# A change to a kernel

A Trainium2 kernel in Tile. Each change is traced through the code before it is run; then its result is given, and at the end why.

## The reference

~~~python
import numpy as np
import jax
import jax.numpy as jnp
def _softmax(x, axis=-1):
    return jax.nn.softmax(x, axis=axis)
def _gelu(x):
    return jax.nn.gelu(x, approximate=True)
def _silu(x):
    return jax.nn.silu(x)
def _sigmoid(x):
    return jax.nn.sigmoid(x)
def _layernorm(x, axis=-1, eps=1e-05):
    m = jnp.mean(x, axis=axis, keepdims=True)
    v = jnp.var(x, axis=axis, keepdims=True)
    return (x - m) / jnp.sqrt(v + eps)
def _scatter_add(tgt, idx, src, axis=0):
    return tgt.at[idx].add(src)
def _segment_sum(src, seg, n):
    return jax.ops.segment_sum(src, seg, n)
kernel_name = 'mk_prb_d1_jaxref_r4_cf94fd'
def setup_inputs(seed: int=0):
    np.random.seed(seed)
    _w = jnp.asarray
    def _L0_attn_setup():
        import jax, jax.numpy as jnp
        import numpy as np
        N_HEAD = 16
        CHUNK = 128
        def _phi(x):
            return jax.nn.elu(x) + 1.0
        def _causal_linear_attn(qp, kp, v):
            B, H, T, D = qp.shape
            NC = T // CHUNK
            def to_chunks(a):
                return a.reshape(B, H, NC, CHUNK, D).transpose(2, 0, 1, 3, 4)
            qc, kc, vc = (to_chunks(qp), to_chunks(kp), to_chunks(v))
            mask = jnp.tril(jnp.ones((CHUNK, CHUNK), dtype=bool))
            def step(carry, blk):
                S, z = carry
                q_c, k_c, v_c = blk
                scores = jnp.einsum('bhcd,bhkd->bhck', q_c, k_c)
                scores = jnp.where(mask, scores, 0.0)
                num = jnp.einsum('bhck,bhke->bhce', scores, v_c) + jnp.einsum('bhcd,bhde->bhce', q_c, S)
                den = scores.sum(-1) + jnp.einsum('bhcd,bhd->bhc', q_c, z)
                S = S + jnp.einsum('bhkd,bhke->bhde', k_c, v_c)
                z = z + k_c.sum(axis=2)
                return ((S, z), (num, den))
            S0 = jnp.zeros((B, H, D, D), dtype=qp.dtype)
            z0 = jnp.zeros((B, H, D), dtype=qp.dtype)
            _, (num, den) = jax.lax.scan(step, (S0, z0), (qc, kc, vc))
            y = num / (den[..., None] + 1e-06)
            y = y.transpose(1, 2, 0, 3, 4).reshape(B, H, T, D)
            return y
        key = jax.random.key(seed)
        k1, k2, k3 = jax.random.split(key, 3)
        B, T, E = (4, 512, 256)
        x = jax.random.normal(k1, (B, T, E), dtype=jnp.float32)
        w_attn = jax.random.normal(k2, (3 * E, E), dtype=jnp.float32) * 0.02
        w_proj = jax.random.normal(k3, (E, E), dtype=jnp.float32) * 0.02
        return {'x': x, 'w_attn': w_attn, 'w_proj': w_proj}
    _L0_attn_in = _L0_attn_setup()
    def _L0_ffn_setup():
        import jax, jax.numpy as jnp
        import numpy as np
        D_MODEL = 256
        D_FF = 1024
        NUM_EXPERTS = 8
        key = jax.random.key(seed)
        ks = jax.random.split(key, 8)
        scale_in = 1.0 / np.sqrt(D_MODEL)
        scale_ff = 1.0 / np.sqrt(D_FF)
        x = jax.random.normal(ks[0], (4, 512, D_MODEL), dtype=jnp.float32)
        gate_w = jax.random.uniform(ks[1], (NUM_EXPERTS, D_MODEL), jnp.float32, -scale_in, scale_in)
        gate_b = jax.random.uniform(ks[2], (NUM_EXPERTS,), jnp.float32, -scale_in, scale_in)
        expert_bias = jnp.zeros((NUM_EXPERTS,), dtype=jnp.float32)
        w1 = jax.random.uniform(ks[3], (NUM_EXPERTS, D_MODEL, D_FF), jnp.float32, -scale_in, scale_in)
        b1 = jax.random.uniform(ks[4], (NUM_EXPERTS, D_FF), jnp.float32, -scale_in, scale_in)
        w2 = jax.random.uniform(ks[5], (NUM_EXPERTS, D_FF, D_MODEL), jnp.float32, -scale_ff, scale_ff)
        b2 = jax.random.uniform(ks[6], (NUM_EXPERTS, D_MODEL), jnp.float32, -scale_ff, scale_ff)
        return {'x': x, 'gate_w': gate_w, 'gate_b': gate_b, 'expert_bias': expert_bias, 'w1': w1, 'b1': b1, 'w2': w2, 'b2': b2}
    _L0_ffn_in = _L0_ffn_setup()
    _d = {'L0_attn_x': _L0_attn_in['x'], 'L0_attn_w_attn': _L0_attn_in['w_attn'], 'L0_attn_w_proj': _L0_attn_in['w_proj'], 'L0_ffn_gate_w': _L0_ffn_in['gate_w'], 'L0_ffn_gate_b': _L0_ffn_in['gate_b'], 'L0_ffn_expert_bias': _L0_ffn_in['expert_bias'], 'L0_ffn_w1': _L0_ffn_in['w1'], 'L0_ffn_b1': _L0_ffn_in['b1'], 'L0_ffn_w2': _L0_ffn_in['w2'], 'L0_ffn_b2': _L0_ffn_in['b2']}
    _x0 = _d['L0_attn_x']
    _d['L0_attn_x'] = jax.random.normal(jax.random.fold_in(jax.random.key(seed), 1), (4, 1024, 256), dtype=_x0.dtype)
    del _x0
    return _d
def reference(L0_attn_x, L0_attn_w_attn, L0_attn_w_proj, L0_ffn_gate_w, L0_ffn_gate_b, L0_ffn_expert_bias, L0_ffn_w1, L0_ffn_b1, L0_ffn_w2, L0_ffn_b2):
    def _L0_attn_ref(x, w_attn, w_proj):
        import jax, jax.numpy as jnp
        import numpy as np
        N_HEAD = 16
        CHUNK = 128
        def _phi(x):
            return jax.nn.elu(x) + 1.0
        def _causal_linear_attn(qp, kp, v):
            B, H, T, D = qp.shape
            NC = T // CHUNK
            def to_chunks(a):
                return a.reshape(B, H, NC, CHUNK, D).transpose(2, 0, 1, 3, 4)
            qc, kc, vc = (to_chunks(qp), to_chunks(kp), to_chunks(v))
            mask = jnp.tril(jnp.ones((CHUNK, CHUNK), dtype=bool))
            def step(carry, blk):
                S, z = carry
                q_c, k_c, v_c = blk
                scores = jnp.einsum('bhcd,bhkd->bhck', q_c, k_c)
                scores = jnp.where(mask, scores, 0.0)
                num = jnp.einsum('bhck,bhke->bhce', scores, v_c) + jnp.einsum('bhcd,bhde->bhce', q_c, S)
                den = scores.sum(-1) + jnp.einsum('bhcd,bhd->bhc', q_c, z)
                S = S + jnp.einsum('bhkd,bhke->bhde', k_c, v_c)
                z = z + k_c.sum(axis=2)
                return ((S, z), (num, den))
            S0 = jnp.zeros((B, H, D, D), dtype=qp.dtype)
            z0 = jnp.zeros((B, H, D), dtype=qp.dtype)
            _, (num, den) = jax.lax.scan(step, (S0, z0), (qc, kc, vc))
            y = num / (den[..., None] + 1e-06)
            y = y.transpose(1, 2, 0, 3, 4).reshape(B, H, T, D)
            return y
        B, T, E = x.shape
        H = N_HEAD
        D = E // H
        qkv = x @ w_attn.T
        q, k, v = jnp.split(qkv, 3, axis=2)
        def heads(a):
            return a.reshape(B, T, H, D).transpose(0, 2, 1, 3)
        y = _causal_linear_attn(_phi(heads(q)), _phi(heads(k)), heads(v))
        y = y.transpose(0, 2, 1, 3).reshape(B, T, E)
        return y @ w_proj.T
    def _L0_ffn_ref(x, gate_w, gate_b, expert_bias, w1, b1, w2, b2):
        import jax, jax.numpy as jnp
        import numpy as np
        D_MODEL = 256
        D_FF = 1024
        NUM_EXPERTS = 8
        gate_logits = jnp.einsum('bsd,ed->bse', x, gate_w) + gate_b + expert_bias
        top_idx = jnp.argmax(gate_logits, axis=-1)
        out = jnp.zeros_like(x)
        for e in range(NUM_EXPERTS):
            mask = (top_idx == e)[..., None].astype(x.dtype)
            h = jax.nn.relu(jnp.einsum('bsd,df->bsf', x, w1[e]) + b1[e])
            y = jnp.einsum('bsf,fd->bsd', h, w2[e]) + b2[e]
            out = out + mask * y
        return out
    x = L0_attn_x
    xn = _layernorm(x, axis=-1)
    x = x + _L0_attn_ref(xn, L0_attn_w_attn, L0_attn_w_proj) + _L0_ffn_ref(xn, L0_ffn_gate_w, L0_ffn_gate_b, L0_ffn_expert_bias, L0_ffn_w1, L0_ffn_b1, L0_ffn_w2, L0_ffn_b2)
    return x
_drawn_inputs = setup_inputs
def setup_inputs(seed=0):
    import zlib
    import numpy as np
    out = dict(_drawn_inputs(seed))
    spreads = {'L0_ffn_expert_bias': (0.0, 0.1)}
    factors = {'L0_attn_w_attn': 6.716, 'L0_attn_w_proj': 6.563, 'L0_ffn_b1': 3.975, 'L0_ffn_b2': 3.165}
    for name, (base, spread) in spreads.items():
        noise = np.random.default_rng([zlib.crc32(name.encode()), seed]).standard_normal(out[name].shape)
        drawn = base * np.exp(spread * noise) if base else spread * noise
        out[name] = jnp.asarray(drawn.astype(out[name].dtype))
    for name, factor in factors.items():
        out[name] = (out[name] * factor).astype(out[name].dtype)
    return out
~~~

## The kernel

This version passes the check below. Parts that the changes do not touch are left out, as marked.

~~~python
from contextlib import ExitStack
import concourse.bass as bass
import concourse.tile as tile
from concourse import mybir
from concourse.masks import make_identity
from concourse._compat import with_exitstack
F32 = mybir.dt.float32
F16 = mybir.dt.float16
I32 = mybir.dt.int32
AF = mybir.ActivationFunctionType
ALU = mybir.AluOpType
AX = mybir.AxisListType
ET = mybir.EngineType
PSUM = bass.MemoryType.PSUM
DRAM = bass.MemoryType.DRAM
CAP = 6
SX = 2.0 ** 11
SNUM = 2.0 ** -25
ONE = 2.0 ** 10
EPS_LN = 1e-5
EPS_DEN = 1e-6
FLT_EXP = 0x7F800000
PRODUCTS = ((0, 0), (0, 1), (1, 0))
# ... lines 24 to 38 left out
):
    nc = tc.nc
    B, T, D = x.shape
    E, _, FF = w1.shape
    P = 128
    N = B * T
    NT = N // P
    TB = T // P
    KD = D // P
    KF = FF // P
    NP = D // 32
    BLK = 2 * P
    NJ = E * CAP
    xf = x.rearrange("b t d -> (b t) d")
    of = out.rearrange("b t d -> (b t) d")
    cp = ctx.enter_context(tc.tile_pool(name="const", bufs=1))
    dp = ctx.enter_context(tc.tile_pool(name="dram", bufs=1, space=DRAM))
    pstack = ctx.enter_context(ExitStack())
    ps = pstack.enter_context(tc.tile_pool(name="ps", bufs=1, space=PSUM))
    def psum(tag, name, dt=F32):
        return ps.tile([P, 512 if dt == F32 else 1024], dt, tag=tag, name=name, bufs={"B": 2}.get(tag, 1))
    idf = cp.tile([P, P], F32, name="idf")
    make_identity(nc, idf)
    idh = cp.tile([P, P], F16, name="idh")
    nc.vector.tensor_copy(idh, idf)
    ones = cp.tile([P, P], F32, name="ones")
    nc.vector.memset(ones, 1.0)
    onesh = cp.tile([P, P], F16, name="onesh")
    nc.vector.memset(onesh, 1.0)
    trih = cp.tile([P, P], F16, name="trih")
    nc.gpsimd.affine_select(trih, onesh, [[1, P]], ALU.is_gt, 0.0, base=0, channel_multiplier=-1)
    cmask = cp.tile([P, NP, 64], F32, name="cmask")
# ... lines 71 to 76 left out
    smask = cp.tile([P, 2, NP, 17], F32, name="smask")
# ... lines 78 to 84 left out
    mhalf = cp.tile([P, 8], F32, name="mhalf")
    nc.vector.memset(mhalf, -0.5)
    def pow2_rsqrt(dst, src, n, pool, nm):
        r = pool.tile([P, n], F32, name=f"p2r_{nm}")
        nc.gpsimd.tensor_tensor(r, src, mhalf[:, 0:n], ALU.pow)
        nc.vector.tensor_scalar(dst.bitcast(I32), r.bitcast(I32), FLT_EXP, None, ALU.bitwise_and)
    wqk = [cp.tile([P, KD, 3, 2, P], F16, name=f"wqkv{h}") for h in range(2)]
    wpj = [cp.tile([P, 2, D], F16, name=f"wpj{h}") for h in range(2)]
    wga = [cp.tile([P, KD, E], F16, name=f"wga{h}") for h in range(2)]
    scl = cp.tile([P, 8], F32, name="scl")
    cqk = cp.tile([P, 2], F32, name="cqk")
    sqk = cp.tile([P, 2], F32, name="sqk")
    cpj = cp.tile([P, 1], F32, name="cpj")
    cga = cp.tile([P, 1], F32, name="cga")
    epsd = cp.tile([P, 1], F32, name="epsd")
    gbt = cp.tile([P, E], F32, name="gbt")
    with tc.tile_pool(name="winit", bufs=1) as wi:
        wr = wi.tile([P, 6, D], F32, name="wr")
        nc.scalar.dma_start(wr, w_attn.rearrange("(c p) i -> p c i", p=P))
        wpr = wi.tile([P, 2, D], F32, name="wpr")
        nc.scalar.dma_start(wpr, w_proj.rearrange("(c p) i -> p c i", p=P))
        wgr = wi.tile([E, D], F32, name="wgr")
        nc.scalar.dma_start(wgr, gate_w)
        gb1 = wi.tile([P, E], F32, name="gb1")
# ... lines 109 to 111 left out
        rn = wi.tile([P, 9], F32, name="rn")
        nc.vector.memset(rn, 0.0)
        junk = wi.tile([P, D], F32, name="junk")
# ... lines 115 to 119 left out
        rm = wi.tile([P, 5], F32, name="rm")
        nc.vector.tensor_reduce(rm[:, 0:4], rn[:, 0:8].rearrange("p (a b) -> p a b", b=2), AX.X, ALU.max)
        nc.vector.tensor_copy(rm[:, 4:5], rn[:, 8:9])
        ra = wi.tile([P, 8], F32, name="ra")
# ... lines 124 to 127 left out
        pw = wi.tile([P, 8], F32, name="pw")
        pow2_rsqrt(pw, ra, 8, wi, "att")
        nc.vector.tensor_scalar(scl[:, 0:5], pw[:, 0:5], 2.0 ** 15, None, ALU.mult)
        ci = wi.tile([P, 5], F32, name="ci")
# ... lines 132 to 137 left out
        def split(pt, shp, hi, lo, col):
            nc.scalar.activation(hi, shp(pt), AF.Copy, scale=scl[:, col : col + 1])
            t = wi.tile([P, D], F32, name="wsp", bufs=2)
            nc.vector.tensor_scalar(t, pt, scl[:, col : col + 1], None, ALU.mult)
            nc.vector.tensor_tensor(lo, shp(t), hi, ALU.subtract)
# ... lines 143 to 154 left out
        wpp = wi.tile([P, 2, 2, P], F32, name="wpp")
# ... lines 156 to 168 left out
        split2 = wi.tile([P, KD * E], F32, name="wsg")
        nc.vector.tensor_scalar(split2, pt, scl[:, 4:5], None, ALU.mult)
        nc.vector.tensor_copy(wga[0].rearrange("p k e -> p (k e)"), split2)
        nc.vector.tensor_tensor(
            wga[1].rearrange("p k e -> p (k e)"), split2, wga[0].rearrange("p k e -> p (k e)"), ALU.subtract
        )
    xres = cp.tile([P, NT, D], F32, name="xres")
    NR = 16
    xT = cp.tile([P, 2 * KD, NR * P], F16, name="xT")
    def ring(t, n=1):
        return slice((t % NR) * P, (t % NR) * P + n * P)
    xn_d = dp.tile([N, 2 * D], F16, name="xn_d")
    lgs = cp.tile([P, NT, E], F32, name="lgs")
    ec = ctx.enter_context(tc.tile_pool(name="ec", bufs=1))
    wps = [ctx.enter_context(tc.tile_pool(name="ewa", bufs=1))]
    sp = ctx.enter_context(tc.tile_pool(name="est", bufs=3))
    lctx = ctx.enter_context(ExitStack())
    lp = lctx.enter_context(tc.tile_pool(name="ln", bufs=3))
    XL = 4
    def load_x(g):
        nc.sync.dma_start(
            xres[:, g * XL : (g + 1) * XL, :], xf[g * XL * P : (g + 1) * XL * P, :].rearrange("(t p) d -> p t d", p=P)
        )
    def ln_stats(t0, n):
        st = lp.tile([P, n, 6], F32, name="st")
        mv = lp.tile([P, n, 2], F32, name="mv")
        for j in range(n):
            nc.vector.bn_stats(st[:, j, :], xres[:, t0 + j, :])
            nc.vector.bn_aggr(mv[:, j, :], st[:, j, :])
        ve = lp.tile([P, n], F32, name="ve")
        nc.vector.tensor_scalar(ve, mv[:, :, 1], EPS_LN, None, ALU.add)
        r0 = lp.tile([P, n], F32, name="r0")
        nc.gpsimd.tensor_tensor(r0, ve, mhalf[:, :n], ALU.pow)
        q0 = lp.tile([P, n], F32, name="q0")
        nc.vector.tensor_tensor(q0, r0, r0, ALU.mult)
        nc.vector.tensor_tensor(q0, q0, ve, ALU.mult)
        nc.vector.tensor_scalar(q0, q0, -0.5 * SX, 1.5 * SX, ALU.mult, ALU.add)
        rs = lp.tile([P, n], F32, name="rs")
        nc.vector.tensor_tensor(rs, r0, q0, ALU.mult)
        return mv, rs
    def ln_tile(t, mu, rs):
        xs = lp.tile([P, D], F32, name="xs")
        nc.vector.tensor_scalar(xs, xres[:, t, :], mu, rs, ALU.subtract, ALU.mult)
        xh = lp.tile([P, 2, D], F16, name="xh")
        nc.gpsimd.tensor_scalar(xh[:, 0, :], xs, 1.0, 0.0, ALU.mult, ALU.add)
        nc.vector.tensor_tensor(xh[:, 1, :], xs, xh[:, 0, :], ALU.subtract)
        nc.sync.dma_start(xn_d[t * P : (t + 1) * P, :], xh.rearrange("p h d -> p (h d)"))
        pt = psum("K", f"ptx{t}", F16)[:, : 4 * P].rearrange("p (c t) -> p c t", c=4)
        for c in range(4):
            nc.tensor.transpose(pt[:, c, :], xh[:, c // 2, (c % 2) * P : (c % 2 + 1) * P], idh)
        nc.scalar.copy(xT[:, :, ring(t)], pt)
    def gate_tile(t):
        lg = psum("T", f"lg{t}")[:, :E]
        i = 0
        for hx, hw in PRODUCTS:
            for k in range(KD):
                nc.tensor.matmul(
                    lg, xT[:, 2 * hx + k, ring(t)], wga[hw][:, k, :], start=(i == 0), stop=(i == 5)
                )
                i += 1
        nc.vector.scalar_tensor_tensor(lgs[:, t, :], lg, cga, gbt, ALU.mult, ALU.add)
    def ln_gen():
        for g in range(NT // 4):
            mv, rs = ln_stats(4 * g, 4)
            for j in range(4):
                ln_tile(4 * g + j, mv[:, j, 0:1], rs[:, j : j + 1])
                if 4 * g + j >= 1:
                    gate_tile(4 * g + j - 1)
                yield
        gate_tile(NT - 1)
        yield
    gidx = cp.tile([P, NJ], I32, name="gidx")
    sidx = cp.tile([P, NJ], I32, name="sidx")
    cnt = cp.tile([P, E], I32, name="cnt")
    def route_gen(rp):
        iot = rp.tile([P, P], F32, name="iot")
        nc.gpsimd.iota(iot, [[1, P]], base=0, channel_multiplier=0, allow_small_or_imprecise_dtypes=True)
        pid1 = rp.tile([P, 1], F32, name="pid1")
        nc.gpsimd.iota(pid1, [[0, 1]], base=1, channel_multiplier=1, allow_small_or_imprecise_dtypes=True)
        tid = rp.tile([P, NT], F32, name="tid")
        nc.gpsimd.iota(tid, [[1, NT]], base=0, channel_multiplier=0, allow_small_or_imprecise_dtypes=True)
        rev = rp.tile([P, NT, E], F32, name="rev")
        nc.gpsimd.iota(rev, [[0, NT], [-1, E]], base=E, channel_multiplier=0, allow_small_or_imprecise_dtypes=True)
        yield
        mx = rp.tile([P, NT], F32, name="mx")
        nc.vector.tensor_reduce(mx, lgs, AX.X, ALU.max)
        eq = rp.tile([P, NT, E], F32, name="eq")
        nc.vector.tensor_tensor(eq, lgs, mx.unsqueeze(2).to_broadcast((P, NT, E)), ALU.is_equal)
        yield
        nc.vector.tensor_tensor(eq, eq, rev, ALU.mult)
        fm = rp.tile([P, NT], F32, name="fm")
        nc.vector.tensor_reduce(fm, eq, AX.X, ALU.max)
        oh = rp.tile([P, NT, E], F16, name="oh")
        nc.vector.tensor_tensor(oh, rev, fm.unsqueeze(2).to_broadcast((P, NT, E)), ALU.is_equal)
        yield
        ohf = oh.rearrange("p t e -> p (t e)")
        prk = psum("T", "prk")[:, : NT * E]
        nc.tensor.matmul(prk, trih, ohf, start=True, stop=True)
        rk = rp.tile([P, NT, E], F32, name="rk")
# ... lines 268 to 270 left out
        ca = rp.tile([P, NT, E], F32, name="ca")
        nc.vector.tensor_copy(ca, pct.rearrange("p (t e) -> p t e", e=E))
        yield
        src = ca
        step = 1
        while step < NT:
            dst = rp.tile([P, NT, E], F32, name="scan", bufs=2)
# ... lines 278 to 287 left out
        rank = rp.tile([P, NT], F32, name="rank")
        nc.vector.tensor_reduce(rank, rk, AX.X, ALU.add)
        yield
        ri = rp.tile([P, NT], I32, name="ri")
        nc.vector.tensor_copy(ri, rank)
        rq = rp.tile([P, NT], I32, name="rq")
        nc.vector.tensor_scalar(rq, ri, 7, None, ALU.logical_shift_right)
        qf = rp.tile([P, NT], F32, name="qf")
        nc.vector.tensor_copy(qf, rq)
        rl = rp.tile([P, NT], F32, name="rl")
        nc.vector.scalar_tensor_tensor(rl, qf, -128.0, rank, ALU.mult, ALU.add)
        yield
        jt = rp.tile([P, NT], F32, name="jt")
        nc.vector.tensor_scalar(jt, fm, -float(CAP), float(E * CAP), ALU.mult, ALU.add)
        nc.vector.tensor_tensor(jt, jt, qf, ALU.add)
        big = rp.tile([P, NT], F32, name="big")
# ... lines 304 to 306 left out
        pf = rp.tile([P, 2 * NJ], F32, name="pf")
        CH = 8
        for c in range(0, NT, CH):
            cc = slice(c, c + CH)
            bt = rp.tile([P, CH, 2, NJ], F16, name="bt", bufs=2)
            at = rp.tile([P, CH, P], F16, name="at", bufs=2)
# ... lines 313 to 336 left out
        tk = rp.tile([P, NJ], F32, name="tk")
        nc.vector.scalar_tensor_tensor(tk, pf[:, NJ:], 128.0, pf[:, :NJ], ALU.mult, ALU.add)
        g0 = rp.tile([P, NJ], F32, name="g0")
# ... lines 340 to 346 left out
    b1t = ec.tile([P, E, KF], F32, name="b1t")
    nsq = ec.tile([P, E, 8], F32, name="nsq")
    ecs = ec.tile([P, E, 8], F32, name="ecs")
    bst = ec.tile([P, E, KF], F32, name="bst")
    WC = KD * FF
    WQ = WC // 2
    experts = {}
    def bias_gen():
        b1r = ec.tile([KF * E, P], F32, name="b1r")
        nc.scalar.dma_start(b1r, b1.rearrange("e (c f) -> (e c) f", f=P))
        nc.gpsimd.memset(nsq, 0.0)
        yield
        pb = psum("T", "pb")[:, : E * KF]
        nc.tensor.transpose(pb, b1r, idf[: KF * E, : KF * E])
        nc.vector.tensor_copy(b1t.rearrange("p e c -> p (e c)"), pb)
        yield
    def expert_gen(e):
        wp = wps[e % len(wps)]
        wh = wp.tile([P, 2 * WC], F16, name="wh")
        wl = wp.tile([P, 2 * WC], F16, name="wl")
        junk = ec.tile([P, WQ], F16, name="junke")
        sc = ecs[:, e, 0:3]
        s12 = ec.tile([P, 2], F32, name=f"s12_{e}")
        nc.scalar.activation(junk[:, :KF], b1t[:, e, :], AF.Square, scale=0.125, accum_out=nsq[:, e, 4:5])
        for m in range(2):
            quarters = []
            for i in range(2 * m, 2 * m + 2):
                wq = sp.tile([P, WQ], F32, name="wq")
# ... lines 375 to 382 left out
                quarters.append(wq)
            yield
            for i in range(2):
                nc.scalar.activation(junk, quarters[i], AF.Square, accum_out=nsq[:, e, 2 * m + i : 2 * m + i + 1])
                yield
            n2 = ec.tile([P, 1], F32, name=f"n2_{e}_{m}")
            nc.vector.tensor_tensor(n2, nsq[:, e, 2 * m : 2 * m + 1], nsq[:, e, 2 * m + 1 : 2 * m + 2], ALU.add)
            if m == 0:
                nc.vector.tensor_tensor(n2, n2, nsq[:, e, 4:5], ALU.add)
            pn = psum("T", f"pn{e}_{m}")[:, 0:1]
            nc.tensor.matmul(pn, ones, n2, start=True, stop=True)
            n3 = ec.tile([P, 1], F32, name=f"n3_{e}_{m}")
            nc.vector.tensor_scalar(n3, pn, 1e-30, None, ALU.add)
            yield
            pow2_rsqrt(s12[:, m : m + 1], n3, 1, ec, f"e{e}_{m}")
            nc.vector.tensor_scalar(sc[:, m : m + 1], s12[:, m : m + 1], 2.0 ** 14, None, ALU.mult)
            if m == 0:
                nc.vector.tensor_scalar(bst[:, e, :], b1t[:, e, :], s12[:, 0:1], 2.0 ** 10, ALU.mult, ALU.mult)
            else:
                nc.vector.scalar_tensor_tensor(sc[:, 2:3], s12[:, 0:1], 2.0 ** 24, s12[:, 1:2], ALU.mult, ALU.mult)
                nc.vector.reciprocal(sc[:, 2:3], sc[:, 2:3])
            yield
            for i in range(2):
                qs_ = slice((2 * m + i) * WQ, (2 * m + i + 1) * WQ)
                col = sc[:, m : m + 1]
                nc.scalar.activation(wh[:, qs_], quarters[i], AF.Copy, scale=col)
                nc.vector.scalar_tensor_tensor(wl[:, qs_], quarters[i], col, wh[:, qs_], ALU.mult, ALU.subtract)
                yield
        experts[e] = dict(
            w1=[w[:, :WC].rearrange("p (k f) -> p k f", k=KD) for w in (wh, wl)],
            w2=[w[:, WC:].rearrange("p (k d) -> p k d", k=KF) for w in (wh, wl)],
# ... lines 414 to 416 left out
    fp = actx.enter_context(tc.tile_pool(name="attf", bufs=2))
    hp = actx.enter_context(tc.tile_pool(name="atth", bufs=2))
    yp = actx.enter_context(tc.tile_pool(name="atty", bufs=2))
    one = actx.enter_context(tc.tile_pool(name="atto", bufs=1))
    NST = 2
    qst = [one.tile([112, NP, BLK], F16, name=f"qst{i}") for i in range(NST)]
    kst = [one.tile([112, 2, NP, BLK], F16, name=f"kst{i}") for i in range(NST)]
    NV = 4
    vts = [[one.tile([P, 2, 2 * NP, 17], F16, name=f"v{i}_{h}") for h in range(2)] for i in range(NV)]
    for i in range(NST):
        nc.gpsimd.memset(qst[i], 0.0)
        nc.gpsimd.memset(kst[i], 0.0)
    for i in range(NV):
        for h in range(2):
            nc.gpsimd.memset(vts[i][h], 0.0)
        nc.gpsimd.memset(vts[i][0][0:64, 0, :, 16:17], ONE)
        nc.gpsimd.memset(vts[i][0][64:128, 1, :, 16:17], ONE)
    SW = 2 * NP * 17
    SH = NP * 17
    hls, kts, ahs, snap, pys, yhs, yTs, pSs = {}, {}, {}, {}, {}, {}, {}, {}
    def qk_part(g, t3):
        if t3 == 0:
            hls[g] = hp.tile([P, 2, 2, 2, BLK], F16, name="hl", bufs=4)
        hl = hls[g]
        tok = ring(2 * g, 2)
        pq = psum("A", f"pq{g}_{t3}").rearrange("p (o t) -> p o t", o=2)
        for o in range(2):
            i = 0
            for hw, hx in PRODUCTS:
                for k in range(KD):
                    nc.tensor.matmul(
                        pq[:, o, :], wqk[hw][:, k, t3, o, :], xT[:, 2 * hx + k, tok], start=(i == 0), stop=(i == 5)
                    )
                    i += 1
        ex = fp.tile([P, 2, BLK], F32, name="ex")
        nc.scalar.activation(ex, pq, AF.Exp, scale=cqk[:, t3 : t3 + 1])
        nc.gpsimd.tensor_scalar(ex, ex, 1.0, -1.0, ALU.min, ALU.add)
        nc.vector.scalar_tensor_tensor(ex, pq, cqk[:, t3 : t3 + 1], ex, ALU.mult, ALU.max)
        ff = fp.tile([P, 2, BLK], F32, name="ff")
        nc.scalar.activation(ff, ex, AF.Identity, scale=sqk[:, t3 : t3 + 1], bias=sqk[:, t3 : t3 + 1])
        nc.gpsimd.tensor_scalar(hl[:, 0, :, t3, :], ff, 1.0, 0.0, ALU.mult, ALU.add)
        nc.vector.tensor_tensor(hl[:, 1, :, t3, :], ff, hl[:, 0, :, t3, :], ALU.subtract)
    def stack_part(g):
        hl = hls[g]
        dd = dp.tile([2, 2, 2, P, BLK], F16, name="qk_d", bufs=3)
        nc.sync.dma_start(dd.rearrange("h o s r t -> r (h o s) t"), hl.rearrange("r h o s t -> r (h o s) t"))
        qs, ks = qst[g % NST], kst[g % NST]
        for o in range(2):
            for j in range(3):
                rw = slice(64 * o + 16 * j, 64 * o + 16 * j + 16)
                nc.sync.dma_start(qs[rw], dd[(0, 0, 1)[j], o, 0].rearrange("(p d) t -> d p t", d=16))
                nc.sync.dma_start(ks[rw, o], dd[(0, 1, 0)[j], o, 1].rearrange("(p d) t -> d p t", d=16))
    def v_part(t):
        vt = vts[t % NV]
        pv = psum("V", f"pv{t}")[:, : 2 * P].rearrange("p (c f) -> p c f", c=2)
        for c in range(2):
            r0 = ring(t).start + 64 * c
            cs = slice(r0, r0 + 64)
            for o in range(2):
                i = 0
                for hx, hw in PRODUCTS:
                    for k in range(KD):
                        nc.tensor.matmul(
                            pv[64 * o : 64 * o + 64, c, :], xT[:, 2 * hx + k, cs], wqk[hw][:, k, 2, o, :],
                            start=(i == 0), stop=(i == 5),
                        )
                        i += 1
        for o in range(2):
            rw = slice(64 * o, 64 * o + 64)
            pvo = pv[rw].rearrange("p c (q e) -> p (c q) e", e=16)
            nc.scalar.mul(vt[0][rw, o, :, 0:16], pvo, 2.0 ** -15)
            nc.vector.scalar_tensor_tensor(
                vt[1][rw, o, :, 0:16], pvo, 2.0 ** -15, vt[0][rw, o, :, 0:16], ALU.mult, ALU.subtract
            )
    def ktr_part(t):
        hl, tl = hls[t // 2], t % 2
        pk = psum("K", f"pk{t}", F16)[:, : 4 * P].rearrange("p (h c f) -> p h c f", h=2, c=2)
        for h in range(2):
            for c in range(2):
                for o in range(2):
                    nc.tensor.transpose(
                        pk[64 * o : 64 * o + 64, h, c, :],
                        hl[:, h, o, 1, tl * P + 64 * c : tl * P + 64 * c + 64], idh,
                    )
        kts[t] = yp.tile([P, 2, 2, P], F16, name="kt", bufs=3)
        nc.scalar.copy(kts[t], pk)
    def score_part(t, c):
        g, tl = t // 2, t % 2
        qs, ks = qst[g % NST], kst[g % NST]
        lt = slice(tl * P + 64 * c, tl * P + 64 * c + 64)
        pc = psum("B", f"pc{t}_{c}").rearrange("p (q t) -> p q t", q=NP)
        for q in range(NP):
            for o in range(2):
                nc.tensor.matmul(pc[64 * o : 64 * o + 64, q, :], ks[:, o, q, lt], qs[:, q, lt], start=True, stop=True)
        sc = fp.tile([P, NP, 64], F32, name="sc", bufs=3)
        nc.vector.tensor_tensor(sc, pc, cmask, ALU.mult)
        ah = hp.tile([P, NP, 64], F16, name="ah", bufs=4)
        al = hp.tile([P, NP, 64], F16, name="al", bufs=4)
        nc.scalar.copy(ah, sc)
        nc.gpsimd.tensor_tensor(al, sc, ah, ALU.subtract)
        ahs[t, c] = (ah, al)
    def state_part(t, c):
        ch = 2 * (t % TB) + c
        if ch == 2 * TB - 1:
            return
        if ch == 0:
            pSs[0] = psum("S", f"pS{t}")[:, :SW]
        pS, kt, vt = pSs[0], kts[t], vts[t % NV]
        for i, (hk, hv) in enumerate(PRODUCTS):
            nc.tensor.matmul(
                pS.rearrange("p (o f) -> p o f", o=2), kt[:, hk, c, :],
                vt[hv][:, :, c * NP : (c + 1) * NP, :].rearrange("p o q e -> p o (q e)"),
                start=(ch == 0 and i == 0), stop=(i == 2), skip_group_check=(ch > 0),
            )
        sf = yp.tile([P, SW], F32, name="sf")
        nc.vector.tensor_tensor(sf, pS, smask.rearrange("p o q e -> p (o q e)"), ALU.mult)
        sh = [yp.tile([P, SW], F16, name=f"sh{h}", bufs=4) for h in range(2)]
        nc.scalar.copy(sh[0], sf)
        nc.gpsimd.tensor_tensor(sh[1], sf, sh[0], ALU.subtract)
        snap[t, c] = sh
    def y_part(t, c):
        ch = 2 * (t % TB) + c
        g, tl = t // 2, t % 2
        if c == 0:
            pys[t] = psum("Y", f"py{t}")[:, :SW].rearrange("p (o q e) -> p o q e", o=2, e=17)
        py, hl, vt = pys[t], hls[g], vts[t % NV]
        lt = slice(tl * P + 64 * c, tl * P + 64 * c + 64)
        rw = slice(64 * c, 64 * c + 64)
        first = True
        if ch > 0:
            sh = snap.pop((t, 0) if c == 1 else (t - 1, 1))
            for o in range(2):
                for hq, hs in PRODUCTS:
                    nc.tensor.matmul(
                        py[rw, o].rearrange("p q e -> p (q e)"), hl[:, hq, o, 0, lt],
                        sh[hs][:, o * SH : (o + 1) * SH], start=first, stop=False,
                    )
                    first = False
        aa = ahs.pop((t, c))
        for q in range(NP):
            for i, (ha, hv) in enumerate(PRODUCTS):
                nc.tensor.matmul(
                    py[rw, :, q, :], aa[ha][:, q, :], vt[hv][:, :, c * NP + q, :],
                    start=first, stop=(q == NP - 1 and i == 2),
                )
                first = False
        if c == 0:
            return
        pyf = pys.pop(t).rearrange("p o q e -> p (o q) e")
        dn = yp.tile([P, 2 * NP], F32, name="dn")
        nc.vector.tensor_scalar(dn, pyf[:, :, 16], epsd, 1.0 / ONE, ALU.add, ALU.mult)
        nc.vector.reciprocal(dn, dn)
        yf = yp.tile([P, 2 * NP, 16], F32, name="yf")
        nc.vector.tensor_tensor(yf, pyf[:, :, 0:16], dn.unsqueeze(2).to_broadcast((P, 2 * NP, 16)), ALU.mult)
        yh = yp.tile([P, 2, D], F16, name="yh")
        yff = yf.rearrange("p q e -> p (q e)")
        nc.gpsimd.tensor_scalar(yh[:, 0, :], yff, 1.0, 0.0, ALU.mult, ALU.add)
        nc.vector.tensor_tensor(yh[:, 1, :], yff, yh[:, 0, :], ALU.subtract)
        yhs[t] = yh
    def ytr_part(t):
        yh = yhs.pop(t)
        pt = psum("T", f"pyt{t}", F16)[:, : 4 * P].rearrange("p (c t) -> p c t", c=4)
        for c in range(4):
            nc.tensor.transpose(pt[:, c, :], yh[:, c // 2, (c % 2) * P : (c % 2 + 1) * P], idh)
        yTs[t] = yp.tile([P, 4, P], F16, name="yT")
        nc.scalar.copy(yTs[t], pt)
    def proj_part(t):
        yT = yTs.pop(t)
        po = psum("T", f"po{t}")[:, :D]
        i = 0
        for hy, hw in PRODUCTS:
            for o in range(2):
                nc.tensor.matmul(po, yT[:, 2 * hy + o, :], wpj[hw][:, o, :], start=(i == 0), stop=(i == 5))
                i += 1
        nc.vector.scalar_tensor_tensor(xres[:, t, :], po, cpj, xres[:, t, :], ALU.mult, ALU.add)
    def take(gen, n):
        for _ in range(n):
            if next(gen, "done") == "done":
                return False
        return True
    for g in range(NT // XL):
        load_x(g)
    ln = ln_gen()
    take(ln, 4)
    ln_done = 4
    rctx = ExitStack()
    def later():
        rp = rctx.enter_context(tc.tile_pool(name="rt", bufs=1))
        yield from bias_gen()
        yield from route_gen(rp)
        yield from expert_gen(0)
    bg = later()
    def on(t, f, *a):
        if 0 <= t < NT:
            f(t, *a)
    for n in range(-4, NT + 2):
        on(n + 1, score_part, 0)
        on(n + 1, state_part, 0)
        on(n, y_part, 0)
        if n % 2 == 0 and 0 <= n // 2 + 2 < NT // 2:
            qk_part(n // 2 + 2, 0)
        elif n % 2 == 1 and 0 <= (n + 3) // 2 < NT // 2:
            qk_part((n + 3) // 2, 1)
            stack_part((n + 3) // 2)
        on(n + 1, score_part, 1)
        on(n + 1, state_part, 1)
        on(n, y_part, 1)
        on(n - 1, ytr_part)
        on(n + 2, v_part)
        on(n + 2, ktr_part)
        on(n - 1, proj_part)
        while ln_done < min(NT + 1, n + 14):
            take(ln, 1)
            ln_done += 1
            if ln_done > 2 * (n + 4) + 7:
                break
        if ln_done > NT:
            take(bg, 3)
    for _ in bg:
        pass
# ... lines 637 to 640 left out
    ps = ctx.enter_context(tc.tile_pool(name="ps2", bufs=1, space=PSUM))
    def psum(tag, name, dt=F32):
        return ps.tile(
            [P, 512 if dt == F32 else 1024], dt, tag=tag, name=name, bufs={"H": 4, "Y": 2}.get(tag, 1)
        )
    yt_d = dp.tile([N, D], F32, name="yt_d")
    ec2 = ctx.enter_context(tc.tile_pool(name="ec2", bufs=1))
    wps.append(ctx.enter_context(tc.tile_pool(name="ewb", bufs=1)))
    tp = ctx.enter_context(tc.tile_pool(name="et", bufs=3))
    b2t = ec2.tile([P, E, D], F32, name="b2t")
# ... lines 651 to 654 left out
    NYO = 4
    yos = [ec2.tile([P, D], F32, name=f"yo{i}") for i in range(NYO)]
    for y in yos:
        nc.gpsimd.memset(y, 0.0)
    scatters = []
    def gather_tile(j):
        xg = tp.tile([P, 2 * D], F16, name="xg", bufs=6)
        nc.gpsimd.indirect_dma_start(
            out=xg, out_offset=None, in_=xn_d[:, :],
            in_offset=bass.IndirectOffsetOnAxis(ap=gidx[:, j : j + 1], axis=0),
        )
        return xg
    def transpose_tile(j, xg):
        pt = psum("T", f"pxt{j}", F16)[:, : 4 * P].rearrange("p (c t) -> p c t", c=4)
        for c in range(4):
            nc.tensor.transpose(pt[:, c, :], xg[:, c * P : (c + 1) * P], idh)
        xgt = tp.tile([P, 4, P], F16, name="xgt")
        nc.scalar.copy(xgt, pt)
        return xgt
    def ffn_tile(w, xgt, yo, j):
        hf = tp.tile([P, KF, P], F32, name="hf", bufs=2)
        hs = [tp.tile([P, KF, P], F16, name=f"hs{h}", bufs=2) for h in range(2)]
# ... lines 677 to 690 left out
        py = psum("Y", f"pye{j}")[:, :D]
# ... lines 692 to 697 left out
    def scatter_tile(j, yo):
        ins = nc.gpsimd.indirect_dma_start(
            out=yt_d[:, :], out_offset=bass.IndirectOffsetOnAxis(ap=sidx[:, j : j + 1], axis=0), in_=yo,
            in_offset=None, bounds_check=N - 1, oob_is_err=False,
        )
        for s in scatters:
            tc.declare_no_dep(ins.ins, s.ins, reason="the tiles scatter to distinct rows")
        scatters.append(ins)
    GA = 4
# ... lines 707 to 727 left out
        for _ in nxt:
            pass
    with tc.tile_pool(name="fin", bufs=4) as op:
        for c in range(NT // 2):
            ya = op.tile([P, 2, D], F32, name="ya")
# ... lines 733 to 736 left out
_INS = [
# ... lines 738 to 740 left out
_OUTS = [((4, 1024, 256), "float32")]
def kernel(**inputs):
# ... lines 743 to 749 left out
    for name in _INS:
        a = _np.ascontiguousarray(inputs[name])
        arrays[f"in_{name}_dram"] = a
        args.append(nc.dram_tensor(f"in_{name}_dram", a.shape, _mybir.dt.from_np(a.dtype), kind="ExternalInput").ap())
    for i, (shape, dtype) in enumerate(_OUTS):
        dt = _mybir.dt.from_np(_np.dtype(dtype))
        args.append(nc.dram_tensor(f"out_{i}_dram", shape, dt, kind="ExternalOutput").ap())
# ... lines 757 to 762 left out
~~~

## The check

Each version is built for the chip and then run in the instruction-level simulator with its race detector on. The run must end, and the outputs must be finite and agree with the reference within bounds. A version can fail by a data race, a semaphore race, a deadlock, NaN or inf, wrong values, a read of memory that it has not written, or a refusal by the build. The simulator fills memory that was never written with NaN and refuses most reads of bytes that still belong to an earlier tile. Tile gives a tile its slot at its first write; tiles of one tag take their slots in the order in which the code first writes them, while other ready work may be reordered; a deadlock over slots is found when the kernel is built.

## Change 1, to the kernel above

~~~diff
--- before.py
+++ after.py
@@ -189,30 +189,42 @@
         nc.sync.dma_start(
             xres[:, g * XL : (g + 1) * XL, :], xf[g * XL * P : (g + 1) * XL * P, :].rearrange("(t p) d -> p t d", p=P)
         )
-    def ln_stats(t0, n):
-        st = lp.tile([P, n, 6], F32, name="st")
-        mv = lp.tile([P, n, 2], F32, name="mv")
-        for j in range(n):
-            nc.vector.bn_stats(st[:, j, :], xres[:, t0 + j, :])
-            nc.vector.bn_aggr(mv[:, j, :], st[:, j, :])
-        ve = lp.tile([P, n], F32, name="ve")
-        nc.vector.tensor_scalar(ve, mv[:, :, 1], EPS_LN, None, ALU.add)
-        r0 = lp.tile([P, n], F32, name="r0")
-        nc.gpsimd.tensor_tensor(r0, ve, mhalf[:, :n], ALU.pow)
-        q0 = lp.tile([P, n], F32, name="q0")
-        nc.vector.tensor_tensor(q0, r0, r0, ALU.mult)
-        nc.vector.tensor_tensor(q0, q0, ve, ALU.mult)
+    lns = {}
+    def ln_stats(t):
+        g, j = t // 4, t % 4
+        if j == 0:
+            lns[g] = dict(
+                st=lp.tile([P, 4, 6], F32, name="st"), mv=lp.tile([P, 4, 2], F32, name="mv", bufs=4),
+                rs=lp.tile([P, 4], F32, name="rs", bufs=4),
+            )
+        d = lns[g]
+        nc.vector.bn_stats(d["st"][:, j, :], xres[:, t, :])
+        nc.vector.bn_aggr(d["mv"][:, j, :], d["st"][:, j, :])
+        if j == 3:
+            d["ve"] = lp.tile([P, 4], F32, name="ve")
+            nc.vector.tensor_scalar(d["ve"], d["mv"][:, :, 1], EPS_LN, None, ALU.add)
+            d["r0"] = lp.tile([P, 4], F32, name="r0")
+            nc.gpsimd.tensor_tensor(d["r0"], d["ve"], mhalf[:, :4], ALU.pow)
+    def ln_rstd(g):
+        d = lns[g]
+        q0 = lp.tile([P, 4], F32, name="q0")
+        nc.vector.tensor_tensor(q0, d["r0"], d["r0"], ALU.mult)
+        nc.vector.tensor_tensor(q0, q0, d["ve"], ALU.mult)
         nc.vector.tensor_scalar(q0, q0, -0.5 * SX, 1.5 * SX, ALU.mult, ALU.add)
-        rs = lp.tile([P, n], F32, name="rs")
-        nc.vector.tensor_tensor(rs, r0, q0, ALU.mult)
-        return mv, rs
-    def ln_tile(t, mu, rs):
+        nc.vector.tensor_tensor(d["rs"], d["r0"], q0, ALU.mult)
+    def ln_norm(t):
+        d, j = lns[t // 4], t % 4
         xs = lp.tile([P, D], F32, name="xs")
-        nc.vector.tensor_scalar(xs, xres[:, t, :], mu, rs, ALU.subtract, ALU.mult)
+        nc.vector.tensor_scalar(xs, xres[:, t, :], d["mv"][:, j, 0:1], d["rs"][:, j : j + 1], ALU.subtract, ALU.mult)
         xh = lp.tile([P, 2, D], F16, name="xh")
         nc.gpsimd.tensor_scalar(xh[:, 0, :], xs, 1.0, 0.0, ALU.mult, ALU.add)
+        lns["xs", t], lns["xh", t] = xs, xh
+    def ln_lo(t):
+        xs, xh = lns.pop(("xs", t)), lns["xh", t]
         nc.vector.tensor_tensor(xh[:, 1, :], xs, xh[:, 0, :], ALU.subtract)
         nc.sync.dma_start(xn_d[t * P : (t + 1) * P, :], xh.rearrange("p h d -> p (h d)"))
+    def ln_tr(t):
+        xh = lns.pop(("xh", t))
         pt = psum("K", f"ptx{t}", F16)[:, : 4 * P].rearrange("p (c t) -> p c t", c=4)
         for c in range(4):
             nc.tensor.transpose(pt[:, c, :], xh[:, c // 2, (c % 2) * P : (c % 2 + 1) * P], idh)
@@ -227,16 +239,6 @@
                 )
                 i += 1
         nc.vector.scalar_tensor_tensor(lgs[:, t, :], lg, cga, gbt, ALU.mult, ALU.add)
-    def ln_gen():
-        for g in range(NT // 4):
-            mv, rs = ln_stats(4 * g, 4)
-            for j in range(4):
-                ln_tile(4 * g + j, mv[:, j, 0:1], rs[:, j : j + 1])
-                if 4 * g + j >= 1:
-                    gate_tile(4 * g + j - 1)
-                yield
-        gate_tile(NT - 1)
-        yield
     gidx = cp.tile([P, NJ], I32, name="gidx")
     sidx = cp.tile([P, NJ], I32, name="sidx")
     cnt = cp.tile([P, E], I32, name="cnt")
@@ -433,11 +435,10 @@
         nc.gpsimd.memset(vts[i][0][64:128, 1, :, 16:17], ONE)
     SW = 2 * NP * 17
     SH = NP * 17
-    hls, kts, ahs, snap, pys, yhs, yTs, pSs = {}, {}, {}, {}, {}, {}, {}, {}
-    def qk_part(g, t3):
+    exs, hls, kts, ahs, snap, pys, yhs, yTs, pSs, scs, sfs, pvs, yfs = {}, {}, {}, {}, {}, {}, {}, {}, {}, {}, {}, {}, {}
+    def qk_pe(g, t3):
         if t3 == 0:
             hls[g] = hp.tile([P, 2, 2, 2, BLK], F16, name="hl", bufs=4)
-        hl = hls[g]
         tok = ring(2 * g, 2)
         pq = psum("A", f"pq{g}_{t3}").rearrange("p (o t) -> p o t", o=2)
         for o in range(2):
@@ -448,25 +449,33 @@
                         pq[:, o, :], wqk[hw][:, k, t3, o, :], xT[:, 2 * hx + k, tok], start=(i == 0), stop=(i == 5)
                     )
                     i += 1
+        col = slice(t3, t3 + 1)
         ex = fp.tile([P, 2, BLK], F32, name="ex")
-        nc.scalar.activation(ex, pq, AF.Exp, scale=cqk[:, t3 : t3 + 1])
-        nc.gpsimd.tensor_scalar(ex, ex, 1.0, -1.0, ALU.min, ALU.add)
-        nc.vector.scalar_tensor_tensor(ex, pq, cqk[:, t3 : t3 + 1], ex, ALU.mult, ALU.max)
-        ff = fp.tile([P, 2, BLK], F32, name="ff")
-        nc.scalar.activation(ff, ex, AF.Identity, scale=sqk[:, t3 : t3 + 1], bias=sqk[:, t3 : t3 + 1])
-        nc.gpsimd.tensor_scalar(hl[:, 0, :, t3, :], ff, 1.0, 0.0, ALU.mult, ALU.add)
-        nc.vector.tensor_tensor(hl[:, 1, :, t3, :], ff, hl[:, 0, :, t3, :], ALU.subtract)
-    def stack_part(g):
+        nc.scalar.activation(ex, pq, AF.Exp, scale=cqk[:, col])
+        x1 = fp.tile([P, 2, BLK], F32, name="x1")
+        nc.scalar.activation(x1, pq, AF.Identity, scale=cqk[:, col], bias=1.0)
+        exs[g, t3] = (ex, x1)
+    def qk_phi(g, t3):
+        ex, x1 = exs[g, t3]
+        nc.vector.scalar_tensor_tensor(ex, ex, 1.0, x1, ALU.min, ALU.max)
+        nc.scalar.activation(hls[g][:, 0, :, t3, :], ex, AF.Copy, scale=sqk[:, t3 : t3 + 1])
+    def qk_lo(g, t3):
+        ex, _ = exs.pop((g, t3))
         hl = hls[g]
-        dd = dp.tile([2, 2, 2, P, BLK], F16, name="qk_d", bufs=3)
-        nc.sync.dma_start(dd.rearrange("h o s r t -> r (h o s) t"), hl.rearrange("r h o s t -> r (h o s) t"))
-        qs, ks = qst[g % NST], kst[g % NST]
+        nc.vector.scalar_tensor_tensor(
+            hl[:, 1, :, t3, :], ex, sqk[:, t3 : t3 + 1], hl[:, 0, :, t3, :], ALU.mult, ALU.subtract
+        )
+        dd = dp.tile([2, 2, P, BLK], F16, name=f"qk_d{t3}", bufs=3)
+        nc.sync.dma_start(dd.rearrange("h o r t -> r h o t"), hl[:, :, :, t3, :])
+        dst = qst[g % NST] if t3 == 0 else kst[g % NST]
         for o in range(2):
             for j in range(3):
                 rw = slice(64 * o + 16 * j, 64 * o + 16 * j + 16)
-                nc.sync.dma_start(qs[rw], dd[(0, 0, 1)[j], o, 0].rearrange("(p d) t -> d p t", d=16))
-                nc.sync.dma_start(ks[rw, o], dd[(0, 1, 0)[j], o, 1].rearrange("(p d) t -> d p t", d=16))
-    def v_part(t):
+                h = ((0, 0, 1), (0, 1, 0))[t3][j]
+                nc.sync.dma_start(
+                    dst[rw] if t3 == 0 else dst[rw, o], dd[h, o].rearrange("(p d) t -> d p t", d=16)
+                )
+    def v_pe(t):
         vt = vts[t % NV]
         pv = psum("V", f"pv{t}")[:, : 2 * P].rearrange("p (c f) -> p c f", c=2)
         for c in range(2):
@@ -481,10 +490,16 @@
                             start=(i == 0), stop=(i == 5),
                         )
                         i += 1
+        pvs[t] = []
         for o in range(2):
             rw = slice(64 * o, 64 * o + 64)
             pvo = pv[rw].rearrange("p c (q e) -> p (c q) e", e=16)
             nc.scalar.mul(vt[0][rw, o, :, 0:16], pvo, 2.0 ** -15)
+            pvs[t].append(pvo)
+    def v_lo(t):
+        vt = vts[t % NV]
+        for o, pvo in enumerate(pvs.pop(t)):
+            rw = slice(64 * o, 64 * o + 64)
             nc.vector.scalar_tensor_tensor(
                 vt[1][rw, o, :, 0:16], pvo, 2.0 ** -15, vt[0][rw, o, :, 0:16], ALU.mult, ALU.subtract
             )
@@ -510,6 +525,9 @@
                 nc.tensor.matmul(pc[64 * o : 64 * o + 64, q, :], ks[:, o, q, lt], qs[:, q, lt], start=True, stop=True)
         sc = fp.tile([P, NP, 64], F32, name="sc", bufs=3)
         nc.vector.tensor_tensor(sc, pc, cmask, ALU.mult)
+        scs[t, c] = sc
+    def score_split(t, c):
+        sc = scs.pop((t, c))
         ah = hp.tile([P, NP, 64], F16, name="ah", bufs=4)
         al = hp.tile([P, NP, 64], F16, name="al", bufs=4)
         nc.scalar.copy(ah, sc)
@@ -530,6 +548,11 @@
             )
         sf = yp.tile([P, SW], F32, name="sf")
         nc.vector.tensor_tensor(sf, pS, smask.rearrange("p o q e -> p (o q e)"), ALU.mult)
+        sfs[t, c] = sf
+    def state_split(t, c):
+        if (t, c) not in sfs:
+            return
+        sf = sfs.pop((t, c))
         sh = [yp.tile([P, SW], F16, name=f"sh{h}", bufs=4) for h in range(2)]
         nc.scalar.copy(sh[0], sf)
         nc.gpsimd.tensor_tensor(sh[1], sf, sh[0], ALU.subtract)
@@ -571,10 +594,12 @@
         yh = yp.tile([P, 2, D], F16, name="yh")
         yff = yf.rearrange("p q e -> p (q e)")
         nc.gpsimd.tensor_scalar(yh[:, 0, :], yff, 1.0, 0.0, ALU.mult, ALU.add)
+        yhs[t] = (yh, yff)
+    def y_lo(t):
+        yh, yff = yhs[t]
         nc.vector.tensor_tensor(yh[:, 1, :], yff, yh[:, 0, :], ALU.subtract)
-        yhs[t] = yh
     def ytr_part(t):
-        yh = yhs.pop(t)
+        yh, _ = yhs.pop(t)
         pt = psum("T", f"pyt{t}", F16)[:, : 4 * P].rearrange("p (c t) -> p c t", c=4)
         for c in range(4):
             nc.tensor.transpose(pt[:, c, :], yh[:, c // 2, (c % 2) * P : (c % 2 + 1) * P], idh)
@@ -596,9 +621,6 @@
         return True
     for g in range(NT // XL):
         load_x(g)
-    ln = ln_gen()
-    take(ln, 4)
-    ln_done = 4
     rctx = ExitStack()
     def later():
         rp = rctx.enter_context(tc.tile_pool(name="rt", bufs=1))
@@ -609,31 +631,54 @@
     def on(t, f, *a):
         if 0 <= t < NT:
             f(t, *a)
-    for n in range(-4, NT + 2):
-        on(n + 1, score_part, 0)
-        on(n + 1, state_part, 0)
-        on(n, y_part, 0)
-        if n % 2 == 0 and 0 <= n // 2 + 2 < NT // 2:
-            qk_part(n // 2 + 2, 0)
-        elif n % 2 == 1 and 0 <= (n + 3) // 2 < NT // 2:
-            qk_part((n + 3) // 2, 1)
-            stack_part((n + 3) // 2)
-        on(n + 1, score_part, 1)
-        on(n + 1, state_part, 1)
-        on(n, y_part, 1)
-        on(n - 1, ytr_part)
-        on(n + 2, v_part)
-        on(n + 2, ktr_part)
-        on(n - 1, proj_part)
-        while ln_done < min(NT + 1, n + 14):
-            take(ln, 1)
-            ln_done += 1
-            if ln_done > 2 * (n + 4) + 7:
-                break
-        if ln_done > NT:
-            take(bg, 3)
-    for _ in bg:
-        pass
+    def ln_ahead(t):
+        on(t, ln_stats)
+        if t % 4 == 0 and 0 < t <= NT:
+            ln_rstd(t // 4 - 1)
+    with tc.manual_schedule():
+        L0, LS = 9, 15
+        for t in range(LS - 5):
+            ln_ahead(t)
+        for t in range(L0 - 5):
+            ln_norm(t)
+            ln_lo(t)
+            ln_tr(t)
+            if t < L0 - 6:
+                gate_tile(t)
+        for n in range(-5, NT + 2):
+            qg, qt = (n + 5) // 2, (n + 5) % 2
+            has_q = qg < NT // 2
+            on(n + 1, score_part, 0)
+            on(n + 1, state_part, 0)
+            on(n - 1, ytr_part)
+            on(n + 1, score_split, 0)
+            on(n + 1, state_split, 0)
+            on(n, y_part, 0)
+            on(n + L0, ln_norm)
+            ln_ahead(n + LS)
+            if has_q:
+                qk_pe(qg, qt)
+            on(n - 1, proj_part)
+            on(n + 1, score_part, 1)
+            on(n + 1, state_part, 1)
+            on(n + L0, ln_lo)
+            if has_q:
+                qk_phi(qg, qt)
+            on(n + 1, score_split, 1)
+            on(n + 1, state_split, 1)
+            on(n, y_part, 1)
+            if has_q:
+                qk_lo(qg, qt)
+            on(n + 2, v_pe)
+            on(n + 2, ktr_part)
+            on(n + 2, v_lo)
+            on(n, y_lo)
+            on(n + L0, ln_tr)
+            on(n + L0 - 1, gate_tile)
+            if n + L0 - 1 > NT:
+                take(bg, 5)
+        for _ in bg:
+            pass
     rctx.close()
     actx.close()
     lctx.close()
~~~

### Trace

1. The hunks, in order.
- `ln_stats`/`ln_rstd`/`ln_norm`/`ln_lo`/`ln_tr` replace `ln_stats`/`ln_tile`. Pool `lp`: `mv` and `rs` get 4 buffers, the rest 3. PSUM tag "K", `xT` ring.
- `ln_gen` is removed.
- `qk_part` becomes `qk_pe`/`qk_phi`/`qk_lo`. `ff` goes and `x1` comes, at the same size. phi is computed by another formula.
- `stack_part` is folded into `qk_lo`. DRAM tags become `qk_d0`, `qk_d1`. The q half goes to `qst` and the k half to `kst`, each after its own `t3`.
- `v_part`, `score_part`, `state_part` and `y_part` are each cut in two, linked by the dictionaries `pvs`, `scs`, `sfs`, `yhs`.
- The main loop starts at n = -5 inside `tc.manual_schedule()`, with L0 = 9 and LS = 15. `bg` takes 5 steps per trip.

2. Layer-norm order. N = 4096, so NT = 32. The prologue runs `ln_ahead(0..9)`: statistics of tiles 0..9, with `ln_rstd(0)` at t = 4 and `ln_rstd(1)` at t = 8. Then tiles 0..3 are normalised and gates 0..2 are done. At n = -5 the loop runs `ln_norm(4)` and `ln_ahead(10)`, then gate 3. In general `ln_rstd(g)` comes at n = 4g-11 and `ln_norm(4g)` at n = 4g-9. The last, `ln_rstd(7)`, runs at n = 17 because the test is `0 < t <= NT`, and `ln_norm(28)` is at n = 19. Each read of `rs` follows its write.
Slots: `mv` of group g is last read by `ln_norm(4g+3)` at n = 4g-6; group g+4 is first written at n = 4g+1. That is free.

3. Ring `xT`. `ln_tr(t)` at n = t-9 overwrites tile t-16, that is tile n-7. The last reader of a tile is `v_pe(t)` at n = t-2, so tile n-7 was finished at trip n-9. `qk_pe` at trip n reads at most tiles n+5 and n+6; tiles up to n+8 are transposed by the trip before. Closed by `on(n + L0, ln_tr)`.

4. phi. `x1 = cqk*pq + 1`; `ex` becomes max(min(exp, 1), x+1). For x > 0 this is x+1; for x < 0 exp(x) is at least x+1, so it is exp(x). That equals elu+1. The high half is `AF.Copy` with a per-partition scale, a form `split` also uses, and the low half is `ex * sqk - hi`. Per the Trainium skill's ScalarE page an ACTIVATE takes scale and bias as immediates or pointers, so `bias=1.0` beside a pointer scale suits the engine. How the builder materialises that constant is not shown.

5. Staging shapes. `dd` is [2, 2, P, BLK], viewed as r h o t, against `hl[:, :, :, t3, :]` = [128, 2, 2, 256]: equal. `dd[h, o]` viewed as d p t is [16, 8, 256], as are `qst[..][rw]` and `kst[..][rw, o]`. The selections (0,0,1) for q and (0,1,0) for k match the removed lines. Rows end at 64+32+16 = 112. Closed.

6. Is the reuse of `qst` and `kst` still in step with the scores? `NST = 2` is untouched; the buffers are fixed tiles from `one`, so Tile gives no fresh slot: the code's own order decides which data a read sees.
Writer: `dst = qst[g % NST] if t3 == 0 else kst[g % NST]`, with `qg, qt = (n + 5) // 2, (n + 5) % 2`. Thus `qst[g%2]` is written at n = 2g-5 and `kst[g%2]` at n = 2g-4.
Reader: `on(n + 1, score_part, c)` with `qs, ks = qst[g % NST], kst[g % NST]`, g = t//2. Tile t is scored at n = t-1.
By hand:
- n = -5: `qst[0]` gets group 0. n = -4: `kst[0]` gets group 0.
- n = -3: `qst[1]` gets group 1. n = -2: `kst[1]` gets group 1.
- n = -1: tile 0 is scored from `qst[0]`, `kst[0]`, correct; later in this trip `qk_lo(2, 0)` writes group 2 into `qst[0]`.
- n = 0: tile 1, still group 0, is scored from `qst[0]`, which now holds group 2, and from `kst[0]`, which still holds group 0. Afterwards `qk_lo(2, 1)` replaces `kst[0]`.

7. Check against the old order: `qk_part(g, 0)` came at n = 2g-4, but it wrote only `hl`; `stack_part(g)` wrote both stacks at n = 2g-3. Tile 2g-3, the last of group g-2, was scored at n = 2g-4, one trip earlier. Now the q stack comes at n = 2g-5, one trip before that score. The k stack comes at n = 2g-4, after both `score_part` calls of that trip, so only q is early.
A middle trip: n = 15 writes `qst[0]` with group 10; n = 16 scores tile 17, group 8, from `qst[0]`. The last: group 15 is written at n = 25 into `qst[1]`, and tile 27, group 13, is scored at n = 26. So all odd tiles 1, 3, ..., 27 are scored with q from 512 tokens later.

8. Which failure class does this give? Tile orders the DMA write after the earlier `score_part` reads and orders the next read after that write, from the access history of the same tile. So it is no race and no unwritten read: the bytes are finite, of the wrong tokens. The intra-chunk scores of those tiles enter numerator and denominator wrongly, while the state part reads q from `hl`, correctly. phi is positive, so the denominator stays positive and no NaN follows. Attention weights inside 64-token chunks of 14 of 32 tiles change by order one, then pass through `w_proj` enlarged 6.563 times. A kernel agreeing through fp16 high/low pairs is moved far beyond rounding.

9. Other slots. `hl` has 4 buffers: first written at n = 2g-5, last read by `y_part` at n = 2g+1, reused at n = 2g+3. `sh` and `ah` have 4: at the write of (n+1, 1) at most four are live, and `y_part(n, 0)` has already ended one of the `ah`. `vts`: `v_pe(t)` at n = t-2 replaces tile t-4, whose `y_part` ran at n = t-4. Banks: "B" 2 plus A, K, T, V, S, Y make 8; each K and T tile in the printed loop is read out before the next is written. `state_split` returns where `state_part` returned early. No printed cycle.

10. `bg` starts at n + 8 > 32, n = 25; `gate_tile(31)` ran at n = 23, so `lgs` is complete. Parts of `route_gen` and `expert_gen` are left out; their PSUM use across yields cannot be traced.

11. Weighing. The early q stack of step 6 is fixed by program order and met on every schedule, giving finite but wrong attention outputs. The unseen constant for `bias=1.0` and the unseen route lines are only possibilities of an earlier stop. The forecast is wrong values.

Verdict before the run: it gives wrong values (chance of passing: 4 in 100).

### Result

The version gave wrong values.

~~~text
output 0 (4, 1024, 256): relative error 2.606e-02 (under 2e-2 is asked for); farthest at (0, 149, 29): 0.9711624383926392 for 0.547566831111908
~~~

## Trying a fix

Steps 6 and 7 found it. Token 149 in (0, 149, 29) lies in odd tile 1, whose `qst[0]` already holds group 2; error 2.606e-02 exceeds 2e-2. The q copies must follow both scores of tile 2g-3, as `kst` copies do; deferring them needs no third stack.

~~~diff
--- before.py
+++ after.py
@@ -460,4 +460,5 @@
         nc.vector.scalar_tensor_tensor(ex, ex, 1.0, x1, ALU.min, ALU.max)
         nc.scalar.activation(hls[g][:, 0, :, t3, :], ex, AF.Copy, scale=sqk[:, t3 : t3 + 1])
+    dds = {}
     def qk_lo(g, t3):
         ex, _ = exs.pop((g, t3))
@@ -468,12 +469,14 @@
         dd = dp.tile([2, 2, P, BLK], F16, name=f"qk_d{t3}", bufs=3)
         nc.sync.dma_start(dd.rearrange("h o r t -> r h o t"), hl[:, :, :, t3, :])
-        dst = qst[g % NST] if t3 == 0 else kst[g % NST]
+        dds[g, t3] = dd
+        if t3 == 0:
+            return
+        dq, dk = dds.pop((g, 0)), dds.pop((g, 1))
+        qs, ks = qst[g % NST], kst[g % NST]
         for o in range(2):
             for j in range(3):
                 rw = slice(64 * o + 16 * j, 64 * o + 16 * j + 16)
-                h = ((0, 0, 1), (0, 1, 0))[t3][j]
-                nc.sync.dma_start(
-                    dst[rw] if t3 == 0 else dst[rw, o], dd[h, o].rearrange("(p d) t -> d p t", d=16)
-                )
+                nc.sync.dma_start(qs[rw], dq[(0, 0, 1)[j], o].rearrange("(p d) t -> d p t", d=16))
+                nc.sync.dma_start(ks[rw, o], dk[(0, 1, 0)[j], o].rearrange("(p d) t -> d p t", d=16))
     def v_pe(t):
         vt = vts[t % NV]
~~~

Both stacks of group g are now filled at the end of trip 2g-4, after tile 2g-3 was scored and three trips before tile 2g is. `qk_d0` lives one trip longer; no SBUF or PSUM is added. The first version built and ran to a comparison, so an early stop is unlikely. What remains is a smaller numerical fault hidden beneath the wrong queries, for which the printed code shows no source. Chance of passing: 94 in 100.

The patched version passed the check.

The patched version passed, which confirms that the q copies came one trip too early; it was not run on a chip. The patch cures the fault: group g enters `qst` only after tile 2g-3 is scored. It gives up the q half's own earlier trip for these copies, so all twelve stack copies of a group come together at n = 2g-4. The `qk_d0` write stays at n = 2g-5. The other hunks were tested only together.

## Why change 1 failed

The rule comes from the code: the fixed buffers of `qst` and `kst` hold whatever the code last wrote, so a group may replace group g-2 only after the last score of that group. Before the change `stack_part` wrote both stacks at n = 2g-3, after tile 2g-3 had been scored at n = 2g-4. Accesses stay ordered, so only values go wrong. A chip following the failing program order would compute the same wrong scores (not run).

The trace in hindsight. The forecast was right. Step 6 decided it, by running writer and reader trips side by side, and step 7 confirmed it against the old order. The run reached the comparison, which settles the doubts on `bias=1.0` in step 4 and on the left-out route lines in step 10, as far as an earlier stop goes. The patched version's pass settles them for the values too, within the bounds of the check. Step 9 on banks and slots holds, since no deadlock was reported.

To carry over. When a write into a hand-indexed set of fixed buffers is moved to an earlier trip, list the trip, and the place within the trip, of each write and of the last read of the data it replaces, separately for each half that was split off. Here the k copies share trip 2g-4 with the last score of group g-2 and are right only because they come after it in that trip.
